# A change to a kernel

A Trainium2 kernel in raw Bass. Each change is traced through the code before it is run; then its result is given, and at the end why.

## The inputs

The reference program's inputs, by name, type and shape:

~~~text
x: float32 [8, 256, 1024]
ctx_4096: float32 [8, 256, 1024]
L0_attn_q_weight: float32 [1024, 1024]
L0_attn_q_scale: float32 [1024]
L0_attn_k_weight: float32 [256, 1024]
L0_attn_k_scale: float32 [256]
L0_attn_v_weight: float32 [256, 1024]
L0_attn_v_scale: float32 [256]
L0_attn_o_weight: float32 [1024, 1024]
L0_attn_o_scale: float32 [1024]
L0_xattn_Wq_d: float32 [1024, 128]
L0_xattn_W_qk: float32 [128, 1024]
L0_xattn_Wkv_d: float32 [1024, 64]
L0_xattn_Wv_u: float32 [64, 1024]
L0_ffn_U1: float32 [1024, 256]
L0_ffn_V1: float32 [256, 5504]
L0_ffn_U2: float32 [2752, 256]
L0_ffn_V2: float32 [256, 1024]
L0_ffn_b1: float32 [5504]
L0_ffn_b2: float32 [1024]
~~~

## The kernel

This version passes the check below. Parts that the changes do not touch are left out, as marked.

~~~python
from contextlib import ExitStack
import concourse.bass as bass
from concourse import mybir
F32 = mybir.dt.float32
F32R = mybir.dt.float32r
F16 = mybir.dt.float16
ALU = mybir.AluOpType
ACT = mybir.ActivationFunctionType
AX = mybir.AxisListType
BATCH, SEQ, D = 8, 256, 1024
P = 128
TOK = BATCH * SEQ
KB = D // P
GT = 512
NG = TOK // GT
TILES = GT // P
GB = GT // SEQ
QT = SEQ // P
HEADS, KV_HEADS = 32, 8
HD = D // HEADS
REP = HEADS // KV_HEADS
KVD = KV_HEADS * HD
XH, XD = 16, 64
XPAIRS = XH // 2
LQ = 128
INTER, RANK = 2752, 256
RB = RANK // P
FB = (INTER + P - 1) // P
# ... lines 29 to 35 stand in the diff
        self.nc, self.ctx = nc, ctx
        self.queue = {e: [] for e in self.ENGINES}
        self.done = {e: ctx.enter_context(nc.semaphore(f"{e}_done")) for e in self.ENGINES[:4]}
        self.count = {e: 0 for e in self.ENGINES}
        self.gate = {e: [] for e in self.ENGINES}
        self.lanes = []
    def op(self, engine, build, waits=(), signal=True):
        waits = self.gate[engine] + list(waits)
# ... lines 44 to 50 left out
    def lane(self, name):
        lane = [self.ctx.enter_context(self.nc.semaphore(name)), 0]
        self.lanes.append(lane)
        return lane
    def dma(self, lane, out, in_, waits=()):
        waits = self.gate["sync"] + list(waits)
        self.gate["sync"] = []
        lane[1] += 16
        self.queue["sync"].append((waits, lambda e: e.dma_start(out, in_), lane[0], 16))
        return (lane[0], lane[1])
    def phase_end(self, apart=()):
        last = [(self.done[e], self.count[e]) for e in self.ENGINES[:4] if self.count[e]]
        last += [(lane[0], lane[1]) for lane in self.lanes if lane[1] and lane not in apart]
        for e in self.ENGINES[1:]:
            self.gate[e] = list(last)
    def emit(self, engine, eng):
        passed = {}
        for waits, build, sem, by in self.queue[engine]:
            for token in waits:
                if token is not None and passed.get(id(token[0]), 0) < token[1]:
                    eng.wait_ge(token[0], token[1])
                    passed[id(token[0])] = token[1]
            ins = build(eng)
            if sem is not None:
# ... lines 75 to 88 stand in the diff
    ctx = ExitStack()
    q = Queues(nc, ctx)
    pe = lambda f, waits=(), signal=False: q.op("tensor", f, waits, signal)
    act = lambda f, waits=(), signal=True: q.op("scalar", f, waits, signal)
    dve = lambda f, waits=(), signal=True: q.op("vector", f, waits, signal)
    pool = lambda f, waits=(), signal=True: q.op("gpsimd", f, waits, signal)
    def sb(name, shape, dt, where=ctx):
        return where.enter_context(nc.sbuf_tensor(name, shape, dt))
    x1 = nc.dram_tensor("x1_scratch", [TOK, D], F32, kind="Internal").ap()
    x2 = nc.dram_tensor("x2_scratch", [TOK, D], F32, kind="Internal").ap()
    rows = lambda a, tile: a[tile * P:(tile + 1) * P, :]
    ident = sb("ident", [P, P], F32)
# ... lines 101 to 104 left out
    xin = Ring(xin_bufs)
    xin_lane = [q.lane(f"xin{i}_loaded") for i in range(3)]
    xres = Ring([sb(f"x_res{i}", [P, D], F32) for i in range(2)])
    xres_lanes = [q.lane(f"x_res{i}_loaded") for i in range(2)]
    store_lanes = [q.lane(f"x_res{i}_stored") for i in range(2)]
# ... lines 110 to 116 left out
    bank = [ctx.enter_context(nc.psum_tensor(f"bank{i}", [P, GT], F32)) for i in range(8)]
# ... lines 118 to 120 left out
    proj = Ring(bank[6:8])
# ... lines 122 to 124 left out
    ident_ok = pool(lambda e: e.tensor_copy(ident16[:, :], ident[:, :]), [c1])
    ones_ok = pool(lambda e: e.memset(ones[:, :], 1.0))
    half_ok = pool(lambda e: e.memset(neg_half[:, :], -0.5))
    def load_rows(src, waits=()):
        buf, users, k = xin.take()
        return buf, k, q.dma(xin_lane[k], buf[:, :], src, list(users) + list(waits))
    def layernorm(buf, k, loaded):
        st, users, sk = bn.take()
        t = [dve(lambda e, i=i: e.bn_stats(st[:, 6 * i:6 * i + 6], buf[:, GT * i:GT * (i + 1)]),
                 [loaded] + users) for i in range(2)]
        t = dve(lambda e: e.bn_aggr(st[:, 12:14], st[:, 0:12]), t)
        dve(lambda e: e.tensor_scalar(st[:, 12:13], st[:, 12:13], -1.0, None, ALU.mult), [t], False)
        t = dve(lambda e: e.tensor_scalar(st[:, 14:15], st[:, 13:14], LN_EPS, None, ALU.add), [t])
        t = pool(lambda e: e.tensor_tensor(st[:, 15:16], st[:, 14:15], neg_half[:, :], ALU.pow), [t, half_ok])
        t = pool(lambda e: e.tensor_scalar(buf[:, :], buf[:, :], st[:, 12:13], st[:, 15:16], ALU.add, ALU.mult), [t])
        bn.used(sk, t)
        return t
    def transpose_tile(src, ready, hi, lo, m, waits, used):
        pieces = []
        for half in range(2):
            def mm(half=half):
# ... lines 146 to 152 left out
                def split():
                    J3 = J[:, :].rearrange("p (k n) -> p k n", k=4)
                    dst = lambda a: a[:, 4 * half:4 * half + 4, m * P:(m + 1) * P]
                    th = act(lambda e: e.activation(dst(hi), J3, ACT.Copy), [t] + waits)
                    tl = dve(lambda e: e.tensor_tensor(dst(lo), J3, as_f32(dst(hi)), ALU.subtract), [th] + waits)
# ... lines 158 to 168 left out
        S, users, sk = scores.take()
# ... lines 170 to 184 left out
    def turn_stage(Pb, pk, te):
        T, users, tk = turned.take()
        for kt in range(QT):
            for qt in range(QT):
                t = pe(lambda e, kt=kt, qt=qt: e.transpose(
                    T[:, kt * SEQ + qt * P:kt * SEQ + (qt + 1) * P],
                    Pb[:, qt * SEQ + kt * P:qt * SEQ + (kt + 1) * P], ident[:, :]),
# ... lines 192 to 200 stand in the diff
        turned.used(tk, t)
        return PT, ptk, t
    AHEAD = 3
    def attention(units, side_work):
        heads = [(u, i) for u in units for i in range(u["heads"])]
        scored, soft, ready, rest = {}, {}, {}, []
        def score(n):
            if n < len(heads):
                u, i = heads[n]
                if i == 0:
                    u.update(u.pop("make")())
                    u["begin"]()
                scored[n] = score_stage(lambda S, w: u["scores"](i, S, w), u["scale"])
        def exp(n):
            if n < len(heads):
                u, i = heads[n]
# ... lines 217 to 219 left out
            score(n)
        exp(0)
        finish = []
        for n in range(len(heads) + 1):
            score(n + AHEAD)
# ... lines 225 to 231 stand in the diff
            for piece in side_work(n):
                r = piece()
                if r:
                    rest.append(r)
            if finish:
                finish.pop(0)()
            if n >= 1:
                u, i = heads[n - 1]
                s = u["set"]
                if i % s == s - 1:
                    u["values"](i // s, [ready.pop(n - s + j) for j in range(s)])
# ... lines 243 to 248 left out
    NSC = (2 * D + 2 * KVD) // P
    QB, VB, OB = KB, KB + KVD // P, KB + 2 * KVD // P
    sc_rows = sb("scale_rows", [NSC, P], F32, mem)
    sc = sb("scale_cols", [P, NSC], F32, mem)
# ... lines 253 to 263 left out
    qst = Ring([sb(f"q_stack{i}", [P, REP, GT], F32R, mem) for i in range(2)])
    OT_hi = sb("attnT_hi", [P, KB, GT], F32R, mem)
    OT_lo = sb("attnT_lo", [P, KB, GT], F32R, mem)
    r_all = sb("recip_all", [P, 4, REP, HD], F32, mem)
    R_sb = sb("recipT", [P, GT], F32, mem)
    OTn = sb("attnT", [P, GT], F32, mem)
    sc_lane = q.lane("scales_loaded")
    st_lanes = [q.lane(f"stack{i}_loaded") for i in range(2)]
    k_lanes = [q.lane(f"k_stack{i}_loaded") for i in range(2)]
    zeroed = []
    t = None
    for src, n, at in ((qs, KB, 0), (ks, KVD // P, QB), (vs, KVD // P, VB), (os_, KB, OB)):
        t = q.dma(sc_lane, sc_rows[at:at + n, :], src.rearrange("(a b) -> a b", b=P))
    J, users, jk = proj.take()
    t = pe(lambda e: e.transpose(J[:, 0:NSC], sc_rows[:, :], ident[0:NSC, 0:NSC]), [t, ident_ok], True)
    sc_ok = dve(lambda e: e.tensor_copy(sc[:, :], J[:, 0:NSC]), [t])
    proj.used(jk, sc_ok)
    chan_ok = {}
    signs_ok = {}
    def sign_pieces(src, tile, idx, dst, at):
        box = {}
        c = slice(idx, idx + 1)
        def load():
            box["w"], box["k"], box["loaded"] = load_rows(rows(src, tile))
        def mean():
            sg, sgu, box["sk"] = sign_ring.take()
            box["sg"] = sg
            t = act(lambda e: e.activation(sg[:, :], box["w"][:, :], ACT.Abs, accum_out=abs_sum[:, c]),
                    [box["loaded"]] + sgu)
# ... lines 293 to 299 left out
        def mm():
            J, users, jk = proj.take()
# ... lines 302 to 313 left out
        last = None
# ... lines 315 to 333 left out
        loads, norms, turns, shared = [], [], [], {}
# ... lines 335 to 355 left out
    def split_scaled(J, jk, t, idx):
        b, bu, bk = hl.take()
        c = chan[:, idx:idx + 1]
        th = act(lambda e: e.activation(b[:, 0, :], J[:, :], ACT.Copy, scale=c), [t, chan_ok[idx]] + bu)
        tl = dve(lambda e: e.scalar_tensor_tensor(b[:, 1, :], J[:, :], c, b[:, 0, :].bitcast(F32),
# ... lines 361 to 387 left out
    def v_piece(pair):
        def mm():
            J, users, jk = proj.take()
            for i in range(2):
                m = 2 * pair + i
                for kb in range(KB):
                    for part in (hT_hi, hT_lo):
                        last = kb == KB - 1 and part is hT_lo
                        t = pe(lambda e, i=i, m=m, kb=kb, part=part, last=last: e.matmul(
                            J[:, i * KVD:(i + 1) * KVD], part[:, kb, m * P:(m + 1) * P], sW[:, kb, D + KVD:D + 2 * KVD],
                            start=kb == 0 and part is hT_hi, stop=last),
                            hT_ready + users + [signs_ok[VB], signs_ok[VB + 1]], last and i == 1)
            hT_users.append(t)
            def rest():
                cvb = cv[:, :].rearrange("p (o n) -> p o n", o=1).to_broadcast([P, 2, KVD])
                t2 = dve(lambda e: e.tensor_tensor(vall[:, 2 * pair:2 * pair + 2, :],
                                                   J[:, :].rearrange("p (o n) -> p o n", o=2), cvb, ALU.mult),
                         [t, cv_ok[0]] + v_users)
                proj.used(jk, t2)
                v_ready.append(t2)
# ... lines 408 to 414 stand in the diff
                box["J"] = proj.take()
            J, users, jk = box["J"]
            for kb in range(c * KB // n_chunks, (c + 1) * KB // n_chunks):
                for part in (hT_hi, hT_lo):
                    last = kb == KB - 1 and part is hT_lo
                    t = pe(lambda e, kb=kb, part=part, last=last: e.matmul(
                        J[:, :], sW[:, kb, tq * P:(tq + 1) * P], part[:, kb, :],
                        start=kb == 0 and part is hT_hi, stop=last), hT_ready + users + [signs_ok[tq]], last)
            if c < n_chunks - 1:
                return None
            hT_users.append(t)
            def rest():
                b, bk, th, tl = split_scaled(J, jk, t, tq)
                st, su, sk = qst.take()
                lane = st_lanes[sk]
                for part, tok, at in ((0, th, (0, 2)), (1, tl, (1,))):
                    for a in at:
                        for i in range(REP):
                            t2 = q.dma(lane, st[a * HD:(a + 1) * HD, i, :].bitcast(F32),
                                       b[i * HD:(i + 1) * HD, part, :].bitcast(F32), [tok] + su + zeroed)
                hl.used(bk, t2)
                q_ready[g, tq] = (st, sk, t2)
            return rest
        return [lambda c=c: chunk(c) for c in range(n_chunks)]
    OT_ready = {}
    def self_unit(g, tq):
# ... lines 441 to 445 left out
        def mk_scores(i, S, waits):
            b, r = divmod(i, REP)
            st, sk, ready = box["q"]
            for a in range(QT):
                t = pe(lambda e, a=a: e.matmul(S[:, a * SEQ:(a + 1) * SEQ],
                                               st[:, r, b * SEQ + a * P:b * SEQ + (a + 1) * P],
                                               kst[:, tq, b * SEQ:(b + 1) * SEQ], start=True, stop=True),
                       waits + zeroed + [ready, kst_ready[tq // (P // HD)]] + box["su"], a == QT - 1)
# ... lines 454 to 460 left out
        def values(b, pts):
            if b == 0:
                box["O"], box["ou"], box["ok"] = attn.take()
            O = box["O"]
            for kt in range(QT):
                for r in range(REP):
                    PT, ptk, tp = pts[r]
                    t = pe(lambda e, kt=kt, r=r, PT=PT: e.matmul(
                        O[r * HD:(r + 1) * HD, b * SEQ:(b + 1) * SEQ], vall[:, b * QT + kt, tq * HD:(tq + 1) * HD],
                        PT[:, kt * SEQ:(kt + 1) * SEQ], start=kt == 0, stop=kt == QT - 1,
                        tile_position=(0, r * HD)), [tp] + v_ready + box["ou"], kt == QT - 1)
                    if kt == QT - 1:
                        probT.used(ptk, t)
            box["o_t"] = t
        def end():
            s = box["sums"]
            t = dve(lambda e: e.reciprocal(s[:, :, :], s[:, :, :]), [box["exp"]])
            t = pool(lambda e: e.tensor_scalar(
                r_all[:, :, :, :].rearrange("p a r d -> p (a r) d"),
                s[:, :, :].rearrange("p a (r o) -> p (a r) o", o=1).to_broadcast([P, 4 * REP, HD]),
# ... lines 481 to 487 stand in the diff
                t2 = pe(lambda e, a=a: e.transpose(J[:, a * P:(a + 1) * P],
                                                   r_all[:, a, :, :].rearrange("p r d -> p (r d)"), ident[:, :]),
                        [t] + users, a == 3)
            r_users.append(t2)
            t3 = act(lambda e: e.activation(R_sb[:, :], J[:, :], ACT.Copy), [t2] + R_users)
            proj.used(jk, t3)
            t4 = dve(lambda e: e.tensor_tensor(OTn[:, :], box["O"][:, :], R_sb[:, :], ALU.mult),
                     [t3, box["o_t"]] + OTn_users)
            R_users[:] = [t4]
            attn.used(box["ok"], t4)
            t5 = pool(lambda e: e.tensor_scalar(OT_hi[:, tq, :], OTn[:, :], 1.0, 0.0, ALU.mult, ALU.add),
                      [t4] + OT_users)
            t6 = pool(lambda e: e.tensor_tensor(OT_lo[:, tq, :], OTn[:, :], OT_hi[:, tq, :].bitcast(F32),
                                                ALU.subtract), [t5] + OT_users)
            OTn_users[:] = [t6]
            OT_ready[tq] = t6
            if tq == KV_HEADS - 1:
                v_users.clear()
                v_users.append(box["o_t"])
        u.update(begin=begin, scores=mk_scores, sums=sums, values=values, end=end, box=box)
# ... lines 508 to 511 left out
        ready = {}
# ... lines 513 to 548 left out
    x1_stored = {}
    cv_ok, co_ok = [None], [None]
    signs_q = [sign_pieces(wq, i, i, sW, i * P) for i in range(KB)]
# ... lines 552 to 556 left out
    loads, norms, turns = ln_pieces(0)
# ... lines 558 to 567 left out
        for piece in items[k][1] if k < len(items) else ():
            piece()
        for piece in items[k - 1][2] if k else ():
# ... lines 571 to 578 left out
    def kvq_pieces(g):
# ... lines 580 to 586 left out
        return {"k": [k_piece(kt) for kt in range(KVD // P)], "v": [v_piece(i) for i in range(TILES // 2)],
                "q": [whole(q_pieces(g, tq)) for tq in range(2)]}
    new = kvq_pieces(0)
    run(new["k"][0])
    run(new["q"][0])
    cv_ok[0] = scale_all(VB, KVD // P, cv)
    for piece in (new["v"][0], new["v"][1], new["q"][1], new["k"][1]):
        run(piece)
# ... lines 595 to 621 stand in the diff
        o_loads, o_work = o_pieces(g)
        last = KV_HEADS - 1
        plan.setdefault((last, 5), []).append(o_loads[0])
        plan.setdefault((last, 7), []).append(o_loads[1])
        if g + 1 < NG:
            loads, norms, turns = ln_pieces(g + 1)
            for i, piece in ((1, loads[0]), (2, loads[1]), (3, loads[2]), (4, norms[0]), (6, norms[1])):
                plan.setdefault((last, i), []).append(piece)
        late = attention(units, lambda n: plan.get(divmod(n, GB * REP), []))
        if g == 0:
            co_ok[0] = scale_all(OB, KB, co)
        if g + 1 < NG:
# ... lines 634 to 636 left out
            order = [norms[2], turns[0][0], turns[0][1], *late, loads[3], turns[1][0], turns[1][1], o_work[0], turns[2][0],
                     turns[2][1], norms[3], o_work[1], o_loads[2], turns[3][0], turns[3][1], o_work[2], new["k"][0],
# ... lines 639 to 641 left out
            for piece in order:
                run(piece)
        else:
            for f in late:
                f()
            for i, piece in enumerate(o_work):
# ... lines 648 to 658 stand in the diff
    actT = Ring([(sb(f"actT_hi{i}", [P, KB, GT], F32R, mem), sb(f"actT_lo{i}", [P, KB, GT], F32R, mem))
                 for i in range(2)])
    wqd = [sb(f"wq_down_{n}", [P, KB, LQ], F32R, mem) for n in ("hi", "lo")]
    wqk = [sb(f"w_qk_{n}", [P, XH * XD], F32R, mem) for n in ("hi", "lo")]
    wkv = [sb(f"wkv_down_{n}", [P, KB, 2, XD], F32R, mem) for n in ("hi", "lo")]
    wvu = sb("wv_up", [P, XH * XD], F32R, mem)
    cq = sb("cq_hi_lo", [P, 2, GT], F32R, mem)
    ckv = Ring([sb(f"ckv{i}", [P, 2, GT], F32R, mem) for i in range(2)])
    xv = sb("xv_all", [P, TILES, XH * XD], F32, mem)
    hl = Ring([sb(f"xhi_lo{i}", [P, 2, GT], F32R, mem) for i in range(2)])
    xst = Ring([sb(f"xq_stack{i}", [P, 2, GT], F32R, mem) for i in range(3)])
    xg = sb("x_group", [P, TILES, D], F32, mem)
# ... lines 671 to 674 left out
    x2_lanes = [q.lane(f"x2_stored{j}") for j in range(XPAIRS)]
    def split_weight(hi, lo, shape_view, waits):
        th = pool(lambda e: e.tensor_scalar(hi, shape_view, 1.0, 0.0, ALU.mult, ALU.add), waits)
        tl = dve(lambda e: e.tensor_tensor(lo, shape_view, hi.bitcast(F32), ALU.subtract), [th])
        return [th, tl]
    raw_lanes = [q.lane(f"raw_weights{i}_loaded") for i in range(4)]
    raw_qd = xg[:, 0, :].rearrange("p (k n) -> p k n", k=KB)
    raw_kvd = xg[:, 1, 0:KB * XD].rearrange("p (k n) -> p k n", k=KB)
    t_qd = q.dma(raw_lanes[0], raw_qd, wq_d.rearrange("(k p) n -> p k n", p=P))
    t_kvd = q.dma(raw_lanes[1], raw_kvd, wkv_d.rearrange("(k p) n -> p k n", p=P))
# ... lines 685 to 699 stand in the diff
        proj.used(jk, tl)
        return [th, tl]
    def down_three(J, users, w, parts, ready):
        n = 0
        for kb in range(KB):
            for wp, ap in ((0, 0), (0, 1), (1, 0)):
                last = kb == KB - 1 and wp == 1
                t = pe(lambda e, kb=kb, wk=w(wp, kb), ap=ap, first=n == 0, last=last: e.matmul(
                    J[:, :], wk, parts[ap][:, kb, :], start=first, stop=last), ready + users, last)
                n += 1
        return t
    def turned_group(g, src, waits, normed):
        state, loads, norms, turns = {"ready": []}, [], [], []
        for m in range(TILES):
            def load(m=m):
                state[m] = load_rows(rows(src, g * TILES + m), waits)
            def norm(m=m):
                if normed:
                    buf, k, loaded = state[m]
# ... lines 719 to 733 left out
    x2_stored = []
    cols = lambda a, g, j: a[g * GT:(g + 1) * GT, j * P:(j + 1) * P].rearrange("(a p) n -> p a n", p=P)
    xg_loaded, xg_reload = {}, []
    def cross_unit(g, j, kv, kvk, kv_ok, v_ok, stacks, n_heads=2 * GB):
        box = {}
        st, sk, ready = stacks[j]
        def begin():
            box["sums"], box["su"], box["sk"] = row_sums.take()
        def mk_scores(i, S, waits):
            b, r = divmod(i, 2)
            for a in range(QT):
                for part in range(2):
                    t = pe(lambda e, a=a, part=part: e.matmul(
                        S[:, a * SEQ:(a + 1) * SEQ], st[:, r, b * SEQ + a * P:b * SEQ + (a + 1) * P],
                        kv[:, part, b * SEQ:(b + 1) * SEQ], start=part == 0, stop=part == 1),
                        waits + [ready] + kv_ok + box["su"], a == QT - 1 and part == 1)
# ... lines 750 to 757 left out
        def values(b, pts):
            if b == 0:
                box["O"], box["ou"], box["ok"] = attn.take()
            O = box["O"]
            for kt in range(QT):
                for r in range(2):
                    PT, ptk, tp = pts[r]
                    t = pe(lambda e, kt=kt, r=r, PT=PT: e.matmul(
                        O[r * XD:(r + 1) * XD, b * SEQ:(b + 1) * SEQ],
                        xv[:, b * QT + kt, (2 * j + r) * XD:(2 * j + r + 1) * XD],
                        PT[:, kt * SEQ:(kt + 1) * SEQ], start=kt == 0, stop=kt == QT - 1,
                        tile_position=(0, r * XD)), [tp] + v_ok + box["ou"], kt == QT - 1)
                    if kt == QT - 1:
                        probT.used(ptk, t)
            box["o_t"] = t
            if j == XPAIRS - 1:
                xv_users[:] = [t]
# ... lines 775 to 784 left out
        def finish(tr, rc, rk):
            o, ok = box["copy"]
            t = box["copied"]
            J, users, jk = proj.take()
            for a in range(TILES):
                t2 = pe(lambda e, a=a: e.transpose(J[:, a * P:(a + 1) * P], o[:, a * P:(a + 1) * P], ident[:, :]),
                        [t] + users, a == TILES - 1)
            OTs.used(ok, t2)
            y, yu, yk = tmp.take()
            heads4 = lambda a: a.rearrange("p (a r d) -> p a r d", a=TILES, r=2)
            t3 = dve(lambda e: e.tensor_tensor(
                heads4(y[:, :]), heads4(J[:, :]),
                rc[:, :, :].rearrange("p a (r o) -> p a r o", o=1).to_broadcast([P, TILES, 2, XD]), ALU.mult),
                [t2, tr] + yu)
            proj.used(jk, t3)
            xr.used(rk, t3)
            xs = xg[:, :, j * P:(j + 1) * P]
            t4 = pool(lambda e: e.tensor_tensor(xs, xs, y[:, :].rearrange("p (a n) -> p a n", a=TILES), ALU.add),
                      [t3, xg_loaded[j]])
            tmp.used(yk, t4)
            stored = q.dma(x2_lanes[j], cols(x2, g, j), xs, [t4])
            x2_stored.append(stored)
            for again in xg_reload:
                again()
            xg_reload.clear()
            if g + 1 < NG:
                def again():
                    xg_loaded[j] = q.dma(xg_lanes[j], xs, cols(x1, g + 1, j), [stored])
                xg_reload.append(again)
        return dict(heads=n_heads, scale=XD ** -0.5, set=2, box=box, begin=begin, scores=mk_scores, sums=sums,
                    values=values, end=end)
    def low_rank(state, w, waits):
        J, users, jk = proj.take()
        t = down_three(J, users, w, state["parts"], state["ready"] + waits)
        actT.used(state["k"], t)
        return lambda hi, lo, hl_users: split_bank(J, jk, t, hi, lo, hl_users)
    def v_up(kv, kv_ok, m, n):
        J, users, jk = proj.take()
# ... lines 823 to 829 stand in the diff
        else:
            t = dve(lambda e: e.tensor_copy(dst, J[:, :]), [t] + xv_users)
        proj.used(jk, t)
        return t
    def xq_piece(j, stacks, cq_ok):
        def mm():
            J, users, jk = proj.take()
            for n, (wp, ap) in enumerate(((0, 0), (0, 1), (1, 0))):
                t = pe(lambda e, wp=wp, ap=ap, n=n: e.matmul(
                    J[:, :], wqk[wp][:, j * P:(j + 1) * P], cq[:, ap, :], start=n == 0, stop=n == 2),
# ... lines 840 to 842 left out
            def rest():
                b, bu, bk = hl.take()
                th, tl = split_bank(J, jk, t, b[:, 0, :], b[:, 1, :], bu)
                st, su, sk = xst.take()
                for part, tok in ((0, th), (1, tl)):
                    for r in range(2):
                        t2 = q.dma(xst_lanes[sk], st[part * XD:(part + 1) * XD, r, :].bitcast(F32),
# ... lines 850 to 854 left out
    def group_inputs(g):
        xs, *x_work = turned_group(g, x1, list(x1_stored.values()), True)
        cs, *c_work = turned_group(g, ctx_in, [], False)
        return xs, cs, *[a + b for a, b in zip(x_work, c_work)]
    xs, cs, loads, norms, turns = group_inputs(0)
    for m in range(3):
        xs[m] = cross_first[m]
    for i in range(2 * TILES):
        run(turns[2 * i])
        run(turns[2 * i + 1])
        if i + 3 < 2 * TILES:
# ... lines 866 to 877 stand in the diff
            cq_split = low_rank(xs, lambda wp, kb: wqd[wp][:, kb, :], wqd_ok)
        ckv_split = low_rank(cs, lambda wp, kb: wkv[wp][:, kb, :, :].rearrange("p c n -> p (c n)"), wkv_ok)
        if g:
            cq_ok = cq_split(cq[:, 0, :], cq[:, 1, :], cq_users)
        kv, ku, kvk = ckv.take()
        kv_ok = ckv_split(kv[:, 0, :], kv[:, 1, :], ku)
        for f in late:
            f()
        if g == 0:
            nxt = group_inputs(1)
            for i in range(3):
                nxt[2][i]()
        stacks = {}
        for j in range(2):
            run(xq_piece(j, stacks, cq_ok))
        v_ok = [v_up(kv, kv_ok, m, n) for m in range(TILES) for n in range(2)]
        plan = {}
        for j in range(XPAIRS):
            if j + 2 < XPAIRS:
                plan[j, 1] = [xq_piece(j + 2, stacks, cq_ok)]
# ... lines 898 to 912 stand in the diff
            for j in range(3):
                def ffn_load(j=j):
                    ffn_first.append(load_rows(rows(x2, j), stored))
                def ffn_norm(j=j):
                    buf, k, loaded = ffn_first[j]
                    ffn_first[j] = buf, k, layernorm(buf, k, loaded)
                plan.setdefault((4 + j, 0), []).append(ffn_load)
                plan.setdefault((5 + j, 0), []).append(ffn_norm)
        late = attention(units, lambda n: plan.get(divmod(n, 2 * GB), []))
# ... lines 922 to 927 left out
    actT = Ring([[sb(f"hT3_{n}", [P, KB, GT], F32R, mem) for n in ("hi", "lo")]])
    u1s = [sb(f"u1_{n}", [P, KB, RANK], F32R, mem) for n in ("hi", "lo")]
    v2s = [sb(f"v2_{n}", [P, RB, D], F32R, mem) for n in ("hi", "lo")]
    v1_all = sb("v1_all", [P, RB, 2, INTER], F32, mem)
    u2_all = sb("u2_all", [P, FB, RANK], F32, mem)
    v1s = Ring([[sb(f"v1_{n}{i}", [P, 2, RB, P], F32R, mem) for n in ("hi", "lo")] for i in range(2)])
    u2s = Ring([[sb(f"u2_{n}{i}", [P, RB, P], F32R, mem) for n in ("hi", "lo")] for i in range(3)])
    pT = Ring([[sb(f"pT{i}_{n}", [P, RB, GT], F32R, mem) for n in ("hi", "lo")] for i in range(2)])
    inner = Ring([sb(f"inner{i}", [P, GT], F32, mem) for i in range(2)])
    inner_hl = Ring([sb(f"inner_hl{i}", [P, 2, GT], F32R, mem) for i in range(2)])
    zT = [sb(f"zT_{n}", [P, RB, GT], F32R, mem) for n in ("hi", "lo")]
    b1_rows = sb("b1_rows", [2 * FB, P], F32, mem)
    b1c = sb("b1_cols", [P, 2 * FB], F32, mem)
    b2_all = sb("b2_all", [P, D], F32, mem)
    b1_lane, b2_lane = q.lane("b1_loaded"), q.lane("b2_loaded")
    CB = 4
    w_lanes = [q.lane(f"inner_weights{i}_loaded") for i in range((FB + CB - 1) // CB)]
    def in_group(g):
        state, loads, norms, turns = turned_group(g, x2, x2_stored[g * XPAIRS:(g + 1) * XPAIRS], True)
        box = {"state": state}
        def down(r, c, n_chunks):
# ... lines 949 to 953 left out
            J, users, jk = box["J"]
            for kb in range(c * KB // n_chunks, (c + 1) * KB // n_chunks):
                for n, (wp, ap) in enumerate(PASSES):
                    last = kb == KB - 1 and n == 2
                    t = pe(lambda e, kb=kb, wp=wp, ap=ap, first=kb == 0 and n == 0, last=last: e.matmul(
                        J[:, :], u1s[wp][:, kb, r * P:(r + 1) * P], state["parts"][ap][:, kb, :], start=first,
                        stop=last), state["ready"] + u1_ok + users, last)
            if c < n_chunks - 1:
                return None
            if r == RB - 1:
                actT.used(state["k"], t)
            parts = box["p"]
            return lambda: box["ok"].extend(split_bank(J, jk, t, parts[0][:, r, :], parts[1][:, r, :], box["pu"]))
        return box, loads, norms, turns, [lambda r=r, c=c: down(r, c, 2) for r in range(RB) for c in range(2)]
    PASSES = ((0, 0), (0, 1), (1, 0))
    box, loads, norms, turns, downs = in_group(0)
# ... lines 970 to 993 stand in the diff
            t = q.dma(w_lanes[c], v1_all[:, :, half, c0:c1],
                      v1[:, half * INTER + c0:half * INTER + c1].rearrange("(r p) n -> p r n", p=P))
        f1 = c1 // P
        t = q.dma(w_lanes[c], u2_all[:, c * CB:f1, :], u2[c0:f1 * P, :].rearrange("(f p) n -> p f n", p=P))
        if f1 * P < c1:
            t = q.dma(w_lanes[c], u2_all[0:FLAST, FB - 1, :], u2[f1 * P:c1, :], [u2_zero])
# ... lines 1000 to 1022 stand in the diff
        (hi, lo), su, sk = v1s.take()
        ready = [w_loaded[f // CB]] + su
        n = P if f < FB - 1 else FLAST
# ... lines 1026 to 1032 stand in the diff
        ok = split_weight(zh[:, :, :], zl[:, :, :], u2f, [w_loaded[f // CB]] + zu)
        return (hi, lo), sk, [th, tl], (zh, zl), zk, ok
    def gate_up_stage(f, w, wk_, w_ok, parts, p_ok):
        banks = []
        for s in range(2):
            G, gu, gk = gate_up.take()
            for r in range(RB):
                for n, (wp, ap) in enumerate(PASSES):
                    last = r == RB - 1 and n == 2
                    t = pe(lambda e, G=G, s=s, r=r, n=n, wp=wp, ap=ap, last=last: e.matmul(
# ... lines 1043 to 1048 left out
        t = act(lambda e: e.activation(a[:, :], G[:, :], ACT.Silu, bias=b1c[:, f:f + 1]), [tg, b1_ok] + au)
        gate_up.used(gk, t)
        t = dve(lambda e: e.scalar_tensor_tensor(a[:, :], U[:, :], b1c[:, FB + f:FB + f + 1], a[:, :],
                                                 ALU.add, ALU.mult), [t, tu])
        gate_up.used(uk, t)
        b, bu, bk = inner_hl.take()
        th = act(lambda e: e.activation(b[:, 0, :], a[:, :], ACT.Copy), [t] + bu)
        tl = dve(lambda e: e.tensor_tensor(b[:, 1, :], a[:, :], b[:, 0, :].bitcast(F32), ALU.subtract), [th] + bu)
# ... lines 1057 to 1062 stand in the diff
                t = pe(lambda e, r=r, n=n, wp=wp, ap=ap: e.matmul(
                    z_banks[r][:, :], w[wp][:, r, :], b[:, ap, :], start=f == 0 and n == 0,
                    stop=f == FB - 1 and n == 2, skip_group_check=True), b_ok + w_ok + z_users,
                    r == RB - 1 and n == 2)
        inner_hl.used(bk, t)
        u2s.used(wk_, t)
        return t
    def z_split(t):
        ok = []
        for r in range(RB):
            hi, lo = (a[:, r, :] for a in zT)
            th = act(lambda e, r=r, hi=hi: e.activation(hi, z_banks[r][:, :], ACT.Copy), [t] + zT_users)
            tl = dve(lambda e, r=r, hi=hi, lo=lo: e.tensor_tensor(lo, z_banks[r][:, :], hi.bitcast(F32),
                                                                  ALU.subtract), [th] + zT_users)
            ok += [th, tl]
        z_users[:] = ok
        return ok
# ... lines 1080 to 1087 stand in the diff
            J, users, jk = proj.take()
            for r in range(RB):
                for i, (wp, ap) in enumerate(PASSES):
                    last = r == RB - 1 and i == 2
                    t = pe(lambda e, r=r, i=i, wp=wp, ap=ap, last=last: e.matmul(
                        J[:, :], zT[ap][:, r, m * P:(m + 1) * P], v2s[wp][:, r, n * GT:(n + 1) * GT],
                        start=r == 0 and i == 0, stop=last), state["z"] + v2_ok + users, last)
            zT_users[:] = [t]
            def rest():
                xs = buf[:, n * GT:(n + 1) * GT]
                t2 = dve(lambda e: e.tensor_tensor(xs, xs, b2_all[:, n * GT:(n + 1) * GT], ALU.add), [loaded, b2_ok])
# ... lines 1099 to 1105 stand in the diff
            pieces += [lambda m=m, n=n: piece(m, n) for n in range(2)]
        return state, loads, pieces
    weights = {0: inner_weights(0)}
    out_state = {}
    out_loads, out_pieces = [], []
    for g in range(NG):
        p_ok, parts, pk = box["ok"], box["p"], box["pk"]
        plan = {f: [] for f in range(FB)}
        for i, piece in enumerate(out_pieces):
            plan[i + 1].append(piece)
            if i in (1, 3):
                plan[i + 2].append(out_loads[i // 2 + 2])
        if g + 1 < NG:
            box, loads, norms, turns, downs = in_group(g + 1)
            for i, f in enumerate((5, 6, 7, 11)):
                plan[f].append(loads[i])
                plan[f + 1].append(norms[i])
            for i, piece in enumerate(turns):
                plan[i + 9].append(piece)
# ... lines 1125 to 1132 stand in the diff
            inner_parts, t_gu = gate_up_stage(f, v, vk, v_ok, parts, p_ok)
            if f + 1 < FB or g + 1 < NG:
                weights[(f + 1) % FB] = inner_weights((f + 1) % FB)
            rests = [piece() for piece in plan[f]]
            if pending:
                z_stage(*pending)
            pending = (f, *inner_parts, *z_weights)
            for r in rests:
                if r:
# ... lines 1142 to 1151 stand in the diff
    with nc.Block() as block:
        @block.sync
        def _(eng):
            q.emit("sync", eng)
            for sem, value in ends:
                eng.wait_ge(sem, value)
        @block.tensor
        def _(eng):
            q.emit("tensor", eng)
        @block.scalar
        def _(eng):
            q.emit("scalar", eng)
        @block.vector
        def _(eng):
            q.emit("vector", eng)
        @block.gpsimd
        def _(eng):
# ... lines 1169 to 1190 left out
~~~

## The check

Each version is built for the chip and then run in the instruction-level simulator with its race detector on. The run must end, and the outputs must be finite and agree with the reference within bounds. A version can fail by a data race, a semaphore race, a deadlock, NaN or inf, wrong values, a read of memory that it has not written, or a refusal by the build. The simulator fills memory that was never written with NaN and refuses most reads of bytes that still belong to an earlier tile.

## Change 1, to the kernel above

~~~diff
--- before.py
+++ after.py
@@ -29,7 +29,7 @@
 FLAST = INTER - (FB - 1) * P
 LN_EPS = 1e-5
 SIGN_EPS = 1e-8
-ON_SCALAR = (1, 4, 6)
+ON_SCALAR_SELF, ON_SCALAR_CROSS = (1, 4, 6), (1, 3, 5, 7)
 class Queues:
     ENGINES = ("tensor", "scalar", "vector", "gpsimd", "sync")
     def __init__(self, nc, ctx):
@@ -75,14 +75,18 @@
                 ins.then_inc(sem, by)
 class Ring:
     def __init__(self, bufs):
-        self.bufs, self.users, self.n = bufs, [[] for _ in bufs], -1
+        self.bufs, self.users, self.n, self.held = bufs, [[] for _ in bufs], -1, set()
     def take(self):
         self.n += 1
+        while self.n % len(self.bufs) in self.held:
+            self.n += 1
+            assert len(self.held) < len(self.bufs), "every buffer is held: the last user was not named"
         k = self.n % len(self.bufs)
-        assert self.n < len(self.bufs) or self.users[k], "taken before its last user was named"
+        self.held.add(k)
         users, self.users[k] = self.users[k], []
         return self.bufs[k], users, k
     def used(self, k, *tokens):
+        self.held.discard(k)
         self.users[k] += tokens
 def build_program(nc, x, ctx_in, wq, qs, wk, ks, wv, vs, wo, os_, wq_d, w_qk, wkv_d, wv_u,
                   u1, v1, u2, v2, b1, b2, out):
@@ -192,9 +196,9 @@
                     te + users, signal=kt == QT - 1 and qt == QT - 1)
         prob.used(pk, t)
         return T, tk, t
-    def evac_stage(T, tk, t, n):
+    def evac_stage(T, tk, t, n, on_scalar):
         PT, ptu, ptk = probT.take()
-        if n % 8 in ON_SCALAR:
+        if n % 8 in on_scalar:
             t = act(lambda e: e.activation(PT[:, :], T[:, :], ACT.Copy), [t] + ptu)
         else:
             t = dve(lambda e: e.tensor_copy(PT[:, :], T[:, :]), [t] + ptu)
@@ -225,7 +229,7 @@
             if n < len(heads):
                 T = turn_stage(*soft.pop(n))
                 exp(n + 1)
-                ready[n] = evac_stage(*T, n)
+                ready[n] = evac_stage(*T, n, heads[n][0]["on_scalar"])
             for r in rest:
                 r()
             rest = []
@@ -408,7 +412,8 @@
             return rest
         return mm
     q_ready = {}
-    def q_pieces(g, tq, n_chunks=4):
+    Q_CHUNKS = KB
+    def q_pieces(g, tq, n_chunks=Q_CHUNKS):
         box = {}
         def chunk(c):
             if c == 0:
@@ -481,7 +486,7 @@
                 1.0, 0.0, ALU.mult, ALU.add), [t] + r_users)
             r_users.clear()
             row_sums.used(box["sk"], t)
-            return [lambda: finish(t)]
+            return [lambda: None, lambda: finish(t)]
         def finish(t):
             J, users, jk = proj.take()
             for a in range(4):
@@ -595,27 +600,28 @@
     cross_first = []
     o_loads, o_left = [], []
     for g in range(NG):
-        units = [{"heads": GB * REP, "make": lambda tq=tq, g=g: self_unit(g, tq)} for tq in range(KV_HEADS)]
+        units = [{"heads": GB * REP, "on_scalar": ON_SCALAR_SELF, "make": lambda tq=tq, g=g: self_unit(g, tq)} for tq in range(KV_HEADS)]
         queries = {}
         plan = {}
         if o_left:
             plan[0, 0], plan[0, 1] = [o_left[0]], [o_left[1]]
         for u in range(KV_HEADS - 2):
-            for i in range(4):
+            for i in range(Q_CHUNKS):
                 def chunk(u=u, i=i, g=g, queries=queries):
                     if i == 0:
                         queries[u] = q_pieces(g, u + 2)
                     return queries[u][i]()
-                plan.setdefault((u, i + 2), []).append(chunk)
+                at = max(0, u * GB * REP + 6 - Q_CHUNKS + i)
+                plan.setdefault(divmod(at, GB * REP), []).append(chunk)
         if g == 0:
             for u in range(KV_HEADS):
-                at_o = (4, 5, 7) if u + 1 < KV_HEADS else (1, 2, 4)
+                at_o = (3, 4, 7) if u + 1 < KV_HEADS else (1, 2, 4)
                 for piece, i in zip(signs_o[u][1:], at_o):
                     plan.setdefault((u, i), []).append(piece)
                 if u + 1 < KV_HEADS:
                     plan.setdefault((u, 5), []).append(signs_o[u + 1][0])
                 if u + 3 < KB:
-                    for piece, i in zip(signs_q[u + 3][1:], (1, 2, 4)):
+                    for piece, i in zip(signs_q[u + 3][1:], (0, 1, 4)):
                         plan.setdefault((u, i), []).append(piece)
                 if u + 4 < KB:
                     plan.setdefault((u, 4), []).append(signs_q[u + 4][0])
@@ -648,11 +654,11 @@
                 run(piece)
                 if i in (1, 3):
                     o_loads[i // 2 + 2]()
-                if i in (2, 3, 4):
-                    cross_first.append(load_rows(rows(x1, i - 2), [x1_stored[i - 2]]))
-                if i in (5, 6, 7):
-                    buf, k, loaded = cross_first[i - 5]
-                    cross_first[i - 5] = buf, k, layernorm(buf, k, loaded)
+                if i < 3:
+                    cross_first.append(load_rows(rows(x1, i), [x1_stored[i]]))
+                if 3 <= i < 6:
+                    buf, k, loaded = cross_first[i - 3]
+                    cross_first[i - 3] = buf, k, layernorm(buf, k, loaded)
     q.phase_end(apart=store_lanes)
     mem.close()
     mem = ExitStack()
@@ -685,15 +691,18 @@
     t_qk = q.dma(raw_lanes[2], xg[:, 2, :], w_qk)
     q.dma(raw_lanes[3], xg[0:XD, 3, :], wv_u)
     t_vu = q.dma(raw_lanes[3], xg[XD:P, 3, :], wv_u)
-    wqd_ok = split_weight(wqd[0][:, :, :], wqd[1][:, :, :], raw_qd, [t_qd])
-    wkv_ok = []
-    for c in range(2):
-        wkv_ok += split_weight(wkv[0][:, :, c, :], wkv[1][:, :, c, :], raw_kvd, [t_kvd])
-    wqk_ok = split_weight(wqk[0][:, :], wqk[1][:, :], xg[:, 2, :], [t_qk])
-    t = pool(lambda e: e.tensor_scalar(wvu[:, :], xg[:, 3, :], 1.0, 0.0, ALU.mult, ALU.add), [t_vu])
-    wvu_ok = dve(lambda e: e.tensor_tensor(wvu[XD:P, :], xg[XD:P, 3, :], wvu[XD:P, :].bitcast(F32),
-                                           ALU.subtract), [t])
-    raw_free = wqd_ok + wkv_ok + wqk_ok + [wvu_ok]
+    wqd_ok, wkv_ok, wqk_ok, wvu_ok = [], [], [], []
+    def split_wqd():
+        wqd_ok.extend(split_weight(wqd[0][:, :, :], wqd[1][:, :, :], raw_qd, [t_qd]))
+    def split_wkv():
+        for c in range(2):
+            wkv_ok.extend(split_weight(wkv[0][:, :, c, :], wkv[1][:, :, c, :], raw_kvd, [t_kvd]))
+    def split_wqk():
+        wqk_ok.extend(split_weight(wqk[0][:, :], wqk[1][:, :], xg[:, 2, :], [t_qk]))
+    def split_wvu():
+        t = pool(lambda e: e.tensor_scalar(wvu[:, :], xg[:, 3, :], 1.0, 0.0, ALU.mult, ALU.add), [t_vu])
+        wvu_ok.append(dve(lambda e: e.tensor_tensor(wvu[XD:P, :], xg[XD:P, 3, :], wvu[XD:P, :].bitcast(F32),
+                                                    ALU.subtract), [t]))
     def split_bank(J, jk, t, hi, lo, waits):
         th = act(lambda e: e.activation(hi, J[:, :], ACT.Copy), [t] + waits)
         tl = dve(lambda e: e.tensor_tensor(lo, J[:, :], hi.bitcast(F32), ALU.subtract), [th] + waits)
@@ -823,7 +832,7 @@
         for part in range(2):
             t = pe(lambda e, part=part: e.matmul(
                 J[:, :], kv[:, part, m * P:(m + 1) * P], wvu[:, n * GT:(n + 1) * GT],
-                start=part == 0, stop=part == 1), kv_ok + [wvu_ok] + users, part == 1)
+                start=part == 0, stop=part == 1), kv_ok + wvu_ok + users, part == 1)
         dst = xv[:, m, n * GT:(n + 1) * GT]
         if n:
             t = act(lambda e: e.activation(dst, J[:, :], ACT.Copy), [t] + xv_users)
@@ -866,12 +875,14 @@
             loads[i + 3]()
         if i + 2 == 3:
             norms[3]()
+        if i < 4:
+            (split_wqd, split_wkv, split_wqk, split_wvu)[i]()
         if i == TILES:
             cq_split = low_rank(xs, lambda wp, kb: wqd[wp][:, kb, :], wqd_ok)
             cq_ok = cq_split(cq[:, 0, :], cq[:, 1, :], cq_users)
     for j in range(XPAIRS):
         xg_loaded[j] = q.dma(xg_lanes[j], xg[:, :, j * P:(j + 1) * P], cols(x1, 0, j),
-                             raw_free + list(x1_stored.values()))
+                             wqd_ok + wkv_ok + wqk_ok + wvu_ok + list(x1_stored.values()))
     late, ffn_first = [], []
     for g in range(NG):
         if g:
@@ -898,15 +909,15 @@
             if g + 1 < NG:
                 xs, cs, loads, norms, turns = nxt
                 plan[j, 0] = [turns[2 * j]]
-                plan[j, 2] = [norms[j + 1]] if j + 1 < len(norms) else []
+                plan[j, 0] += [norms[j + 1]] if j + 1 < len(norms) else []
                 plan[j, 3] = [turns[2 * j + 1]] + ([loads[j + 3]] if j + 3 < len(loads) else [])
         if g + 1 < NG:
-            plan[0, 0].insert(0, norms[0])
+            nxt[3][0]()
         if g + 2 < NG:
             nxt = group_inputs(g + 2)
             for j in range(3):
                 plan[5 + j, 3].append(nxt[2][j])
-        units = [{"heads": 2 * GB, "make": lambda j=j: cross_unit(g, j, kv, kvk, kv_ok, v_ok, stacks)}
+        units = [{"heads": 2 * GB, "on_scalar": ON_SCALAR_CROSS, "make": lambda j=j: cross_unit(g, j, kv, kvk, kv_ok, v_ok, stacks)}
                  for j in range(XPAIRS)]
         if g + 1 == NG:
             stored = x2_stored[0:XPAIRS]
@@ -970,24 +981,18 @@
     first_state = box["state"]
     for m in range(3):
         first_state[m] = ffn_first[m]
-    t = pool(lambda e: e.memset(b1_rows[:, :], 0.0))
-    for i in range(2):
-        q.dma(b1_lane, b1_rows[i * FB:i * FB + FB - 1, :],
-              b1[i * INTER:i * INTER + (FB - 1) * P].rearrange("(a b) -> a b", b=P), [t])
-        t2 = q.dma(b1_lane, b1_rows[i * FB + FB - 1:i * FB + FB, 0:FLAST],
-                   b1[i * INTER + (FB - 1) * P:(i + 1) * INTER].rearrange("(a b) -> a b", a=1), [t])
-    J, users, jk = proj.take()
-    t = pe(lambda e, J=J: e.transpose(J[:, 0:2 * FB], b1_rows[:, :], ident[0:2 * FB, 0:2 * FB]), [t2] + users, True)
-    b1_ok = dve(lambda e, J=J: e.tensor_copy(b1c[:, :], J[:, 0:2 * FB]), [t])
-    proj.used(jk, b1_ok)
     u1_ok, v2_ok = [], []
+    u1_raw = []
     for i in range(2):
         buf, users, k = xres.take()
         b3 = buf[:, :].rearrange("p (k n) -> p k n", k=4)
         t = q.dma(xres_lanes[k], b3, u1[i * 4 * P:(i + 1) * 4 * P, :].rearrange("(k p) n -> p k n", p=P), users)
+        u1_raw.append((b3, k, t))
+    def split_u1(i):
+        b3, k, t = u1_raw[i]
         ok = split_weight(u1s[0][:, 4 * i:4 * i + 4, :], u1s[1][:, 4 * i:4 * i + 4, :], b3, [t])
         xres.used(k, *ok)
-        u1_ok += ok
+        u1_ok.extend(ok)
     def load_inner_weights(c):
         c0, c1 = c * CB * P, min(INTER, (c + 1) * CB * P)
         for half in range(2):
@@ -1000,23 +1005,34 @@
         return t
     u2_zero = pool(lambda e: e.memset(u2_all[:, FB - 1, :], 0.0))
     w_loaded = {0: load_inner_weights(0)}
+    t = pool(lambda e: e.memset(b1_rows[:, :], 0.0))
+    for i in range(2):
+        q.dma(b1_lane, b1_rows[i * FB:i * FB + FB - 1, :],
+              b1[i * INTER:i * INTER + (FB - 1) * P].rearrange("(a b) -> a b", b=P), [t])
+        t2 = q.dma(b1_lane, b1_rows[i * FB + FB - 1:i * FB + FB, 0:FLAST],
+                   b1[i * INTER + (FB - 1) * P:(i + 1) * INTER].rearrange("(a b) -> a b", a=1), [t])
+    w_loaded[1] = load_inner_weights(1)
     for i in range(2 * TILES):
         run(turns[i])
         if i == 1:
             loads[3]()
         if i == 3:
             norms[3]()
+        if i in (1, 3):
+            split_u1((i - 1) // 2)
+    J, users, jk = proj.take()
+    t = pe(lambda e, J=J: e.transpose(J[:, 0:2 * FB], b1_rows[:, :], ident[0:2 * FB, 0:2 * FB]), [t2] + users, True)
+    b1_ok = dve(lambda e, J=J: e.tensor_copy(b1c[:, :], J[:, 0:2 * FB]), [t])
+    proj.used(jk, b1_ok)
     for p in downs:
         run(p)
-    for c in range(1, len(w_lanes)):
-        w_loaded[c] = load_inner_weights(c)
-    for i in range(RB):
+    b2_ok = q.dma(b2_lane, b2_all[:, :], b2.rearrange("(o n) -> o n", o=1).to_broadcast([P, D]))
+    def load_v2(i):
         buf, users, k = xres.take()
         t = q.dma(xres_lanes[k], buf[:, :], rows(v2, i), users)
         ok = split_weight(v2s[0][:, i, :], v2s[1][:, i, :], buf[:, :], [t])
         xres.used(k, *ok)
-        v2_ok += ok
-    b2_ok = q.dma(b2_lane, b2_all[:, :], b2.rearrange("(o n) -> o n", o=1).to_broadcast([P, D]))
+        v2_ok.extend(ok)
     gate_up = Ring(bank[0:4])
     z_banks = [bank[4], bank[5]]
     def inner_weights(f):
@@ -1026,7 +1042,7 @@
         if n < P:
             ready = [pool(lambda e, a=a: e.memset(a[:, :, :, :].bitcast(F32), 0.0), su) for a in (hi, lo)] + ready
         gu = v1_all[:, :, :, f * P:f * P + n].rearrange("p r s n -> p s r n")
-        th = pool(lambda e: e.tensor_scalar(hi[:, :, :, 0:n], gu, 1.0, 0.0, ALU.mult, ALU.add), ready)
+        th = act(lambda e: e.activation(hi[:, :, :, 0:n], gu, ACT.Copy), ready)
         tl = pool(lambda e: e.tensor_tensor(lo[:, :, :, 0:n], gu, hi[:, :, :, 0:n].bitcast(F32), ALU.subtract), [th])
         (zh, zl), zu, zk = u2s.take()
         u2f = u2_all[:, f, :].rearrange("p (r n) -> p r n", r=RB)
@@ -1057,6 +1073,7 @@
         inner.used(ak, tl)
         return (b, bk, [th, tl]), tu
     z_users, zT_users = [], []
+    last_lanes = [q.lane(f"last_out_stored{m}") for m in range(TILES)]
     def z_stage(f, b, bk, b_ok, w, wk_, w_ok):
         for r in range(RB):
             for n, (wp, ap) in enumerate(PASSES):
@@ -1080,8 +1097,9 @@
     def out_group(g):
         state, loads, pieces = {}, [], []
         def load(m):
-            buf, users, k = xres.take()
-            t = q.dma(xres_lanes[k], buf[:, :], rows(x2, g * TILES + m), users + x2_stored[g * XPAIRS:(g + 1) * XPAIRS])
+            ring, lanes = (xin, xin_lane) if g == NG - 1 and m >= 2 else (xres, xres_lanes)
+            buf, users, k = ring.take()
+            t = q.dma(lanes[k], buf[:, :], rows(x2, g * TILES + m), users + x2_stored[g * XPAIRS:(g + 1) * XPAIRS])
             state[m] = buf, k, t
         def piece(m, n):
             buf, k, loaded = state[m]
@@ -1099,7 +1117,10 @@
                 t2 = dve(lambda e: e.tensor_tensor(xs, J[:, :], xs, ALU.add), [t, t2])
                 proj.used(jk, t2)
                 if n == 1:
-                    xres.used(k, q.dma(store_lanes[k], rows(out, g * TILES + m), buf[:, :], [t2]))
+                    if g == NG - 1:
+                        q.dma(last_lanes[m], rows(out, g * TILES + m), buf[:, :], [t2])
+                    else:
+                        xres.used(k, q.dma(store_lanes[k], rows(out, g * TILES + m), buf[:, :], [t2]))
             return rest
         for m in range(TILES):
             loads.append(lambda m=m: load(m))
@@ -1125,8 +1146,17 @@
             for i, piece in enumerate(downs):
                 plan[i + 17].append(piece)
         out_state, out_loads, out_pieces = out_group(g)
+        if g == 0:
+            for c in range(2, len(w_lanes)):
+                def more(c=c):
+                    w_loaded[c] = load_inner_weights(c)
+                plan[CB * (c - 2)].insert(0, more)
+            for i in range(RB):
+                plan[3 + CB * i].append(lambda i=i: load_v2(i))
         plan[FB - 2].append(out_loads[0])
         plan[FB - 1].append(out_loads[1])
+        if g == NG - 1:
+            plan[FB - 1] += out_loads[2:]
         pending = None
         for f in range(FB):
             v, vk, v_ok, *z_weights = weights.pop(f)
@@ -1142,10 +1172,8 @@
                     r()
         pT.used(pk, t_gu)
         out_state["z"] = z_split(z_stage(*pending))
-    for i, piece in enumerate(out_pieces):
+    for piece in out_pieces:
         run(piece)
-        if i in (1, 3):
-            out_loads[i // 2 + 2]()
     q.phase_end()
     ends = list(q.gate["sync"])
     mem.close()
~~~

### Trace

1. Hunks in order.
- `ON_SCALAR` becomes two tuples, passed to `evac_stage` through `heads[n][0]["on_scalar"]`.
- `Ring` gains `held`; `take` skips held slots.
- `q_pieces` uses 8 chunks instead of 4; the plan index becomes `max(0, u*8+6-8+i)`.
- `end` of the self unit returns two lambdas.
- Sign-piece slots move; `cross_first` loads and norms move earlier.
- Weight splits become four functions run in the turn loop; `wvu_ok` becomes a list.
- Cross plan: norms move to `(j,0)`, and `norms[0]` runs at once.
- FFN: b1 moves, u1 split is deferred, v2 and weight loads go into the plan, `th` moves to ScalarE, the last group's loads use `xin`, stores use `last_lanes`.

2. Ring arithmetic. `take` raises `n`, skips slots in `held`, adds `k`, and returns the users. Is the assert right? With all slots held, the first skip asserts, so there is no endless loop. With one slot of two held, `len(held)=1<2` passes. Semaphore lanes are tied to `k`, so skipping keeps slot and lane paired. Users of a skipped slot remain for its next take. A slot released without tokens would be free with no waits; every printed `used` names at least one token.

3. Rings taken and never released. Old code tolerated this on a first round only. `qst`, `xst`, `sign_ring`, `ckv` and `hl` have releases partly in omitted lines; the old assert required users by the second round, so those releases exist for reused slots. The new assert fires only when all slots are held, and the old assert fired whenever the slot next in turn was held, so the new one is weaker.

4. `proj` has two banks, 6 and 7. Q pieces now hold a bank across 8 heads. For u=0, `at`=0,0,0,1,2,3,4,5. For u=1, `at`=6..13, and for u=5 `at`=38..45. The `rest` of unit 0's last chunk at n=5 runs at n=6 before side work, where unit 1's chunk 0 takes a bank. Through units 0 to 5 one q bank is held nearly always, leaving the other for sign turns, left-over o pieces and `finish`. Each one-shot piece takes in `mm` and releases in its `rest` at the next n. Two one-shots at the same n, or one shot plus a live q bank, must therefore be counted.

5. Group 0 sign pieces at n (unit u, i): `signs_o[u]` at 3, 4, 7 and `signs_q[u+3]` at 0, 1, 4, with loads at 5 and 4. Pieces are load, mean, then two more whose names are omitted apart from `mm`, so `[1:]` is mean, a middle one and `mm`. At i=4 the o-piece's second member and the q-piece's third coincide; at i=7 the o-piece's third. The previous slots (4,5,7) and (1,2,4) put the first o-member with the third q-member at 4. If the second member also takes a bank, then q's third and o's second at n=4 plus the q bank would be three of two, and the builder's assert would fire. The shape of the printed code bears on this: `signs_o[u + 1][0]` is the load, `mean` comes next, and the q members at 0, 1, 4 would similarly take a bank at 1. Only `def mm()` is seen in the printed remainder, with about six lines before it.

6. Does the last unit tell more? Its o slots stay (1,2,4). The old chunks sat at i=2..5 of units 0 to 5, so a q bank was held at 2..5, while q-sign members sat at 1, 2 and 4 and o-members at 4, 5, 7. Were both second and third members bank takers, the o-second at 5 would have shared with the q bank: two by count, but the old assert went by the slot next in turn. At n=4, of second and third members, the old plan had only q-third. So this count alone does not exclude a bank-taking second member. What would it compute? `abs_sum[:, c]` is accumulated over the row on each partition. Another member plausibly signs the weights. Three pieces come after load: mean, `mm` and one more.

7. With `mm` second, bank takers are at i=4 (o) and i=1 (q). With `mm` third they are at 7 (o) and 4 (q). Either way one sign bank per n. Only if two members take banks is there a third. The deciding lines are left out.

8. `finish` of a self unit: `end` runs when values finish at n=8(u+1), the sign q first member is at i=0 of that n, and `finish` now comes one step later by `finish.pop(0)()`, which runs after `side_work` at n=8(u+1)+1 or +2. Old code ran it one step earlier. `finish` takes and releases inside itself, after side work at that n. Side pieces at n hold banks until the next n. Where is the clash? At n≡1 in unit u+1, q-second may hold one bank and the q chunk another; `finish` then finds both held if it runs at n≡1. The end-of-unit call is in omitted lines; the list has a leading no-op precisely to move `finish` one step on. If `finish` is filled at n≡0 after the pop, the no-op pops at n≡1 and `finish` at n≡2. At i=2 there is no sign piece and only the q bank is held; its chunk 4 (at 10) is in progress. One bank is free. The slots 0, 1, 4 leave 2 empty, consistent with this.

9. Matmul group interleaving: a q bank accumulates in its own PSUM bank, so no other `start=True` clears its `has_written` bits. Eight chunks cover kb 0..7, one each; `last` is true at c=7 only. `hT` readiness is unchanged. Query u+2 is ready at n=8u+6 via `rest`; score for unit u+2 begins at 8(u+2)-3. `signs_ok[u+2]`: for tq=3 (u=1), chunk 0 is now at n=6 and `signs_ok[3]` must be set by then. `signs_q[3][1:]` run at u=0, i=0,1,4, with `rest` at 5. For tq=7, u=5: n=38; `signs_q[7]` at u=4, n=36. The key exists. `qst` take happens in `rest`, at 8u+6, the same n as before.

10. `OT` consumers: last unit's `finish` sits in `late`, ahead of `o_work[0]` in `order`. `rest` from the extra lambda is None and `run` is applied to `*late`; it was applied before to callables too. `for f in late: f()` also takes None returns.

11. `cross_first`: loads at i=0,1,2 need `x1_stored[i]`. o_work has two pieces per tile by `o_loads[i//2+2]` at i in 1,3, so `x1_stored[1]` would exist after i=3 if pieces come (m, n). But `o_work` in `order` has indices per piece, `o_work[0]`, `[1]`, `[2]` among turns, with `o_left` used for later groups. Old code used `x1_stored[i-2]` at i=2,3,4: index 0 at 2, index 1 at 3, index 2 at 4. `x1_stored` keys are absolute tiles 0..15; 0..2 were stored in group 0, long before g=3. So the keys exist and no KeyError arises. `xin` slots: three, all free once layernorm turns of the group end, as before; with `o_loads` in `xres`. Norm at 3..5 follows its load.

12. Weight splits: `split_wqd` at i=0 precedes i=TILES=4, where `wqd_ok` is read; `wkv_ok` is filled before the g loop; `wqk_ok` is read in `xq_piece` as a list. `low_rank` computes `state["ready"] + waits` at call time, after filling. `xg` reload waits on all four lists, placed after the loop. `wvu_ok` holds only the subtract, which itself waited on the pool op; good.

13. Cross plan: `plan[j,0] = [turns[2*j]]` then norms[j+1]; the later 0-slot norms follow. `norms[0]` runs at once: `nxt[2][0]` load was issued earlier. `turns[2j]` needs norm j: norm j at (j-1,0). Loads j+3 at (j,3) precede norm j+3 at (j+2,0). `xin` has three: loads 0,1,2; load 3 at (0,3) after turn pieces 0,1. Fine. With `nxt` rebound after `nxt[3][0]()`, order is right.

14. FFN start: b1 is loaded with `t` memset; `t2` is the second half's last DMA on `b1_lane`, value 64, all increments. But `load_inner_weights(1)` and `for i ...` do not rebind `t2` at module level. `load_inner_weights` has a local `t`. During turns `run` does not touch them. `u1_raw` holds both `xres` slots until `split_u1` at i=1 and 3; no other `xres` take occurs. `u1_ok` is filled before `downs`.

15. `load_v2` at f=3, 7 of g=0; used by out pieces in g=1, `v2_ok` filled. `w_loaded[c]` for c≥2: `more` at f=4(c-2): c=2 at f=0, c=5 at f=12. FB=22, so six lanes. `inner_weights(f+1)` for f+1=8 runs at f=7; done. `plan[...]` is executed after `inner_weights` at the same f, yet seven ahead suffices.

16. `th` on ScalarE writes F32R from F32, 4 dims `p s r n`, waited by `tl` and by the gate stage `[th, tl]`. For the last block, `ready` includes memsets. ScalarE order: `inner_weights(f+1)` after the gate stage; su waits on earlier gate matmuls, already queued ahead, no cycle.

17. Last group: `out_loads[2:]` take `xin` at f=21 of g=3; `xin` slots were released by turns. `m=2,3` store via `last_lanes[m]`, each 16. `phase_end` includes those lanes, so `ends` waits for them. The slots are not released, nor needed. `xres` users: m=0,1 loaded at f=20, 21 after g=2's four tiles freed both; g=2 pieces run at f=1..8, loads 2,3 at 3 and 5. `out_pieces` end plain; loads 2,3 came earlier. `xin_lane` in FIFO reuse waits on users that followed the earlier load.

18. `last_lanes` adds four semaphores; the Trainium skill gives 256 per core and printed lanes stay far below.

19. Weighing: the riskiest new access is the `proj` bank around the moved sign slots and `finish`; `self.held` and its assert govern it, and slot 2 is left free. The rest closes on `wait` lists. The forecast is that it passes, with the omitted sign pieces the residual risk of a build assertion.

Verdict before the run: it passes the check (chance of passing: 80 in 100).

### Result

The version failed with a data race.

~~~text
PsumBankConflict: PSUM bank conflict (core 0): PE WRITE(bank7) and the earlier DVE READ(bank7) both use PSUM bank 7, partitions 0-31, and nothing orders them: the earlier instruction is DVE instruction #1 and engine PE is only synchronized with DVE instructions through #0.
Prior Instruction I-13640 : DVE TensorCopy wait:S[tensor_done]>=1 out=[dt.float32@scale_cols_set:[[20, 128], [1, 20]]] in=[dt.float32@bank7_set:[[512, 128], [1, 20]]]  update:S[vector_done]++1
Current Instruction I-1435 :  PE Matmult wait:S[scalar_done]>=2 out=[dt.float16@bank7_set:[[1024, 128], [1, 128]]] in=[dt.float16@ident16_set:[[128, 128], [1, 128]], dt.float16@sign0_set:[[1024, 128], [1, 128]]] start_tensor_calc=True stop_tensor_calc=True is_transpose=True tile_size=(128, 128) tile_position=(0, 0) 
~~~

## Trying a fix

The DVE `TensorCopy` into `scale_cols` reads bank7, while a PE sign transpose into bank7 waits only on `scalar_done`. PE is synchronized with DVE through #0, and the copy is #1. The scale transpose and copy stand directly in `build_program`, and their lambdas name `J` without binding it. `emit` calls them at the end, after the b1 code has rebound the same `J`. The scale `take` is the first printed one of `proj`, so the ring very likely booked bank6 and left bank7's users empty for the sign piece. The changed `take` and piece counts turned b1's bank from bank6 to bank7. The late name is old; the new rotation exposed it. Both lambdas must keep the `J` they took, as b1's `J=J` does. No other printed lambda names a rebound bank.

~~~diff
--- before.py
+++ after.py
@@ -280,6 +280,6 @@
         t = q.dma(sc_lane, sc_rows[at:at + n, :], src.rearrange("(a b) -> a b", b=P))
     J, users, jk = proj.take()
-    t = pe(lambda e: e.transpose(J[:, 0:NSC], sc_rows[:, :], ident[0:NSC, 0:NSC]), [t, ident_ok], True)
-    sc_ok = dve(lambda e: e.tensor_copy(sc[:, :], J[:, 0:NSC]), [t])
+    t = pe(lambda e, J=J: e.transpose(J[:, 0:NSC], sc_rows[:, :], ident[0:NSC, 0:NSC]), [t, ident_ok], True)
+    sc_ok = dve(lambda e, J=J: e.tensor_copy(sc[:, :], J[:, 0:NSC]), [t])
     proj.used(jk, sc_ok)
     chan_ok = {}
~~~

Both scale instructions now use the bank that `proj.take()` booked, so the next writer of that bank receives `sc_ok` and the sign piece may take the other one freely. No buffer, semaphore or instruction is added, and the ring asserts already held during the build. The remaining risk is a fault hidden behind this very early one: the moved splits, the `xin` loads of the last group or the ScalarE split. Their printed waits close, which weighs towards a pass. Chance of passing: 86 in 100.

The patched version passed the check.

The run confirms that binding `J` in the two scale lambdas clears the fault and that no second one that the check sees lay behind it; the patched version was not run on a chip. It is a cure: no wait is added, and no part of the change is given up. The try's flat statement that b1's bank went "from bank6 to bank7" rests on left-out takes; bank6 before the change is only likely. Its "piece counts" is not borne out either: `q_pieces` still takes one bank for all its chunks. In the printed code, the skip over held slots can change its bank. No run tested either binding alone.

## Why change 1 failed

The deciding rule is Python's, applied by `emit`: a lambda without a default argument reads a name at `build(eng)`, after all of `build_program` has traced. The ring files waits under the bank taken, but the access goes to the bank that the name holds at the end.

Before the change nothing but chance protected these lines. They had the same lambdas and the same rebinding, and most likely b1's take fell on the bank that the scale block had taken.

On a chip the pair is equally unordered: the Trainium skill's PSUM page says a TensorE write meeting a VectorE read in one bank and quadrant raises `PSUM_COLLISION` and spoils data. Whether they overlap in time was not run.

The trace in hindsight. What step 14 states holds, but it missed the fault. It looked at the moved b1 block, asked of its names only whether `t2` is rebound, and never asked about `J`, which `J, users, jk = proj.take()` rebinds in `build_program` itself. Step 2 holds for `take` itself, but it did not ask about a lambda that looks up `J` only at emission.

The b1 lambdas read `lambda e, J=J:` while the scale ones read `lambda e:`. That contrast, `build(eng)` in `emit`, and a changed sequence of `proj` takes showed before the run that the scale bank hung on the last rebinding of `J`, and that this could now differ. The exact bank needs takes that are left out, but the exposure did not.

Step 19 named `proj` as the riskiest place, yet for a builder assertion, and its "The rest closes on `wait` lists" is false: the wait list was filed under one bank while the access went to another. Steps 5 to 8 spent their care on guesses about unseen sign pieces. Step 8's "At i=2 there is no sign piece" is false for the last unit, whose `at_o` is `(1, 2, 4)`; this did not cause the failure.

To carry over. When instruction lambdas are called after tracing, check each free variable for a later rebinding in the same scope. Where a change alters a ring's order of takes or moves the last rebinding, recheck which buffer such a lambda really gets.
